# A change to a kernel

A Trainium2 kernel in raw Bass. Each change is traced through the code before it is run; then its result is given, and at the end why.

## The inputs

From the reference program:

~~~python
kernel_name = 'mk_gps_d1_gnn_r32_6f88d7'
~~~

The reference program's inputs, by name, type and shape:

~~~text
x: float32 [625, 256]
src: int32 [20625]
dst: int32 [20625]
edge_attr_64: float32 [20625, 64]
L0_gnn_Wn: float32 [3, 256, 256]
L0_gnn_bn: float32 [3, 256]
L0_gnn_We: float32 [3, 64, 256]
L0_gnn_be: float32 [3, 256]
L0_gnn_Wc: float32 [3, 512, 256]
L0_gnn_bc: float32 [3, 256]
L0_gnn_gamma: float32 [3, 256]
L0_gnn_beta: float32 [3, 256]
L0_mix_t: float32 [4]
L0_mix_w_qkv: float32 [256, 384]
L0_mix_mem_kv: float32 [2, 4, 32, 4]
L0_mix_w_out: float32 [128, 256]
L0_mix_b_out: float32 [256]
L0_mix_g_out: float32 [256]
L0_mix_g_pre: float32 [256]
L0_ffn_w1s: float32 [255, 256]
L0_ffn_b1s: float32 [255]
L0_ffn_w2s: float32 [255, 256, 256]
L0_ffn_b2s: float32 [255, 256]
~~~

## The kernel

This version passes the check below. Parts that the changes do not touch are left out, as marked.

~~~python
import numpy as np
import concourse.bass as bass
from concourse import mybir
from contextlib import ExitStack
F32 = mybir.dt.float32
BF16 = mybir.dt.bfloat16
F16 = mybir.dt.float16
I32 = mybir.dt.int32
ALU = mybir.AluOpType
ACT = mybir.ActivationFunctionType
AX = mybir.AxisListType
N = 625
D = 256
TP = 128
NT = 5
R = NT * TP
LAST = N - 4 * TP
DE = 64
EP = 125
EC = 5
NG = 20625 // (EP * EC)
RB = 8
ERB, ERG = 4, 3
WD = 25
NWD = 25
JW = WD * NT
E_AT, E_STEP = 3202, 191
NL = 3
H, DH, MEM = 4, 32, 4
HID = H * DH
LEVELS = 8
NODES = 2 ** LEVELS - 1
LEAVES = 2 ** (LEVELS - 1)
WIN = 128
NW = 5
RING = 32
PAIRS = RING // 2
NLHS = 3
EPS_LN = 1e-5
EPS_NORM = 1e-12
SORTED = range(1, LEVELS)
UNITS = [0] + [2 ** l + NW - 1 for l in SORTED]
BASE = [sum(UNITS[:l]) for l in range(LEVELS + 1)]
U = BASE[-1]
COLS = [slice(BASE[l], BASE[l + 1]) for l in range(LEVELS)]
HALF = ((0, 512), (512, R))
class Chain:
    def __init__(self, eng, sem):
        self.eng, self.sem, self.n = eng, sem, 0
    def __call__(self, ins):
        ins.then_inc(self.sem, 1)
        self.n += 1
    def wait(self):
        self.eng.wait_ge(self.sem, self.n)
def rows(i):
    return TP if i < NT - 1 else LAST
def graph_layer(nc, x, src, dst, edge, Wn, bn, We, be, Wc, bc, gamma, beta, w_qkv, mem_kv, w_out, b_out, g_out,
                g_pre, w1s, b1s, w2s, b2s, out):
    ctx = ExitStack()
    with ctx:
        def sem(name):
            return ctx.enter_context(nc.semaphore(name))
        def sb(name, shape, dt=F32):
            return ctx.enter_context(nc.sbuf_tensor(name, shape, dt))
        def part(region, at, p, *dims):
            n = int(np.prod(dims))
            names = "abcd"[:len(dims)]
            flat = region[0:p, at:at + n]
            if len(dims) == 1:
                return flat
            return flat.rearrange(f"p ({' '.join(names)}) -> p {' '.join(names)}", **dict(zip(names, dims)))
        def part16(region, at, p, dt, *dims):
            n = int(np.prod(dims))
            names = "abcd"[:len(dims)]
            flat = region[0:p, at:at + n // 2].bitcast(dt)
            if len(dims) == 1:
                return flat
            return flat.rearrange(f"p ({' '.join(names)}) -> p {' '.join(names)}", **dict(zip(names, dims)))
# ... lines 79 to 95 left out
        zeros_b = sb("zeros_b", [128, 512], BF16)
        below = sb("below", [128, 128], BF16)
        iota = sb("iota", [128, R], F16)
        row0 = sb("row0", [128, 1])
        kk = sb("kk", [128, U])
        mkv = sb("mkv", [HID, 2, MEM])
        mkvT = sb("mkvT", [MEM, 2, HID])
        thr = sb("thr", [NG, 28])
        lim = sb("lim", [NG, 2])
        cmp_i = sb("cmp_i", [NG, 2, 28])
        tw = sb("tw", [NG, 2, 2])
        tl = sb("tl", [NG, 5])
        over = sb("over", [NG, 4])
        tab_row = sb("tab_row", [1, 5, NG])
        tab_e = sb("tab_e", [1, 2, NG], I32)
        tab_any = sb("tab_any", [1, 1], I32)
        anyf = sb("anyf", [1, 1])
        idxT = sb("idxT", [EP, 3, EC, NG])
        stats = sb("stats", [128, NT, 6])
        mv = sb("mv", [128, NT, 2])
        rv = sb("rv", [128, 2, NT])
        rstd = sb("rstd", [128, NT])
        cnt = sb("cnt", [128, NT])
        rc = sb("rc", [128, NT])
        rch = sb("rch", [128, NT])
        cols = sb("cols", [128, NT, LEVELS])
        colp = sb("colp", [128, NT, LEVELS, 3], BF16)
        colr = sb("colr", [128, NT, LEVELS])
        rank_low = sb("rank_low", [128, NT])
        rank = sb("rank", [128, NT])
        rowid = sb("rowid", [128, NW])
        F4 = sb("F4", [128, LEVELS, NW - 1])
        nid = sb("nid", [128, U])
        lhs = sb("lhs", [128, NLHS, 2, WIN])
        reg_q = sb("reg_q", [128, 11740])
        reg_r = sb("reg_r", [128, 25768])
        reg_m = sb("reg_m", [128, 1218])
        bcr = part(reg_m, 0, 1, NL, D)
        vrow = part(reg_m, 768, 13, D)
        bd = part(reg_m, 1024, HID, HID)
        e65 = part(reg_m, 1152, 1, 66)
        er = part(reg_q, 0, EP, ERB * ERG, 2, EC * DE)
        qkv = part(reg_q, 7680, 128, NT, 3 * HID)
        qT = part(reg_q, 9600, HID, R)
        small = reg_q[:, 10240:11740]
        jhot = part16(reg_r, 0, EP, BF16, RB * EC, 2, 128)
        dhot = part16(reg_r, 5120, EP, BF16, RB * EC, 2 * TP)
        bhot = part16(reg_r, 10240, EP, BF16, RB * EC, 128)
        elo = part(reg_r, 12800, EP, RB, EC, 66)
        iota_w = part16(reg_r, 15440, 128, F16, NWD, 128)
        wn = part(reg_r, 17040, 128, 2, NL, D)
        wc = part(reg_r, 18576, 128, 4, NL, D)
        we = part(reg_r, 21648, DE, NL, D)
        wq = part(reg_r, 22416, 128, 2, 3 * HID)
        wo = part(reg_r, 23184, HID, D)
        w1 = part(reg_r, 23440, 128, 2, D)
        WnT = part(reg_r, 23952, 128, 2, 2, D)
        lhs_e = part(reg_r, 24976, 128, 2, NL, 66)
        lhs_n = part(reg_r, 25372, 128, 2, NL, 66)
        idxi = reg_r[0:NG, 5120:5120 + 2 * N].bitcast(I32).rearrange("p (j e) -> p j e", j=2)
        src_hi = reg_r[0:NG, 6370:6370 + N].bitcast(I32)
        idxf = part(reg_r, 6995, NG, 3, N)
        dst_f = part(reg_r, 8870, NG, N)
        wide_j = part16(reg_r, 0, EP, BF16, EC, NWD, 128)
        wide_d = part16(reg_r, 8000, EP, BF16, EC, R)
        wide_b = part16(reg_r, 9600, EP, BF16, EC, 128)
        key_all = part(reg_r, 9920, EP, 2, EC, NG)
        key_old = part(reg_r, 10250, EP, 2, EC, NG)
        bases = part(reg_r, 10580, EP, 2, NG)
        row_b = part(reg_r, 10646, 1, 2, NG)
        AT = part(reg_q, 0, 128, NT, R)
        sq = part(reg_q, 7680, 128, NT, D)
        z2 = part(reg_q, 3200, 128, NT, D)
        xhat = part(reg_q, 4480, 128, NT, D)
        y = part(reg_q, 5760, 128, NT, D)
        ET = part(reg_q, 7680, 66, R)
        rc_row = part(reg_q, 8320, 128, R)
        steps = part(reg_r, 17040, 128, NWD, 128)
        diag = part(reg_q, 8960, 128, NT, TP)
        E_sb = part(reg_q, 9600, 128, NT, 66)
        xf = part(reg_q, 10240, 128, NT, D)
        logit = part(reg_q, 0, 128, NT, 256)
        gw = part(reg_q, 1280, 128, NT, 256)
        path = part(reg_q, 3200, 128, NT, 256)
        root = part(reg_q, 4480, 128, NT, D)
        xp = part16(reg_r, 17040, 128, BF16, 3, NT, D)
        Pm = part16(reg_r, 18960, 128, BF16, NT, R)
        rb = part(reg_r, 20560, 128, NT, LEAVES)
        leafb = part16(reg_r, 21200, 128, BF16, NT, LEAVES)
        under = part16(reg_r, 21520, 128, BF16, NT, LEAVES)
        G4 = part(reg_r, 21840, 128, NW - 1, LEAVES)
        cmp = part(reg_r, 22352, 128, U, NW - 1)
        pos = part(reg_r, 23488, 128, NT, 256)
        xin_flat = xin[:, :, :].rearrange("p t d -> p (t d)")
        sel = xin_flat[0:3 * LEVELS, 0:512].bitcast(BF16).rearrange("p (q r) -> p q r", q=LEVELS)
        first = part(xin_flat, 512, 1, 2, U)
        W12_flat = W12[:, :, :, :].rearrange("p k l d -> p (k l d)")
        gwT = part(W12_flat, 0, 128, 2, R)
        xsT = part(W12_flat, 1280, 128, 2, R)
        leaf_rows = W12_flat[0:3 * LEVELS, 2560:2880].bitcast(BF16)
        win = part(reg_r, 24768, 128, U)
        pre = part(reg_r, 25050, 128, LEAVES)
        tab_pe = reg_m[0:1, 0:2 * U].bitcast(I32).rearrange("p (f u) -> p f u", f=2)
        tab_v = reg_m[0:1, 2 * U:3 * U].bitcast(I32)
        slotf = reg_m[0:1, 3 * U:4 * U].bitcast(I32)
        ring = part(reg_r, 0, 128, PAIRS, 2 * 2 * D)
        ring_flat = reg_r[:, 0:RING * 2 * D]
        xs = part(reg_q, 7680, 128, 2, 3 * R)
        nrow = reg_q[:, 0:3 * R].bitcast(I32)
        nleaf = reg_q[:, 3 * R:4 * R].bitcast(I32)
        PmT = part(reg_r, 17040, 128, NW, R)
        rank_row = part(reg_r, 20560, 128, R)
        rdiag = part(reg_r, 21200, 128, NT, TP)
        os_ = part(reg_q, 3200, 128, NW, D)
        fin = part(reg_q, 4480, 128, NT, D)
        ps = ctx.enter_context(nc.psum_tensor("ps", [128, 8, 512], F32))
        ps_flat = ps[:, :, :].rearrange("p b c -> p (b c)")
        in_idx, in_x, in_vec, in_we, in_bc, in_wq, in_mkv, in_wo, in_w1s, in_late = (
            sem(n) for n in ("in_idx", "in_x", "in_vec", "in_we", "in_bc", "in_wq", "in_mkv", "in_wo", "in_w1s",
                             "in_late"))
        in_w = [sem(f"in_w{l}") for l in range(NL)]
        in_er = [sem(f"in_er{b}") for b in range(ERB)]
        in_ring = [sem(f"in_ring{b}") for b in range(PAIRS)]
        s_out = sem("stored")
        v_chain, s_chain, g_chain = sem("v_chain"), sem("s_chain"), sem("g_chain")
        x_pad, made = sem("x_pad"), sem("made")
        MADE = {n: i + 1 for i, n in enumerate((
            "ident", "lhs", "e65", "ones", "thr", "iota", "iota_w", "below", "row0", "kk", "ones_b", "zeros_b", "bd",
            "lo_ones"))}
        idx_ready, p_idx, idx_T, tabs_e = sem("idx_ready"), sem("p_idx"), sem("idx_T"), sem("tabs_e")
        p_vec, lhs_cols, p_we, s_we = sem("p_vec"), sem("lhs_cols"), sem("p_we"), sem("s_we")
        p_wnT, s_wnT, p_raug, s_raug, p_w12, s_w12 = (sem(n) for n in (
            "p_wnT", "s_wnT", "p_raug", "s_raug", "p_w12", "s_w12"))
        var_r, s_rstd, xn_ready, p_xnT, s_hT, wq_ready = (sem(n) for n in (
            "var_r", "s_rstd", "xn_ready", "p_xnT", "s_hT", "wq_ready"))
        ss_ready, s_nrm, s16_ready, p_qkv, s_qkv = (sem(n) for n in ("ss_ready", "s_nrm", "s16_ready", "p_qkv", "s_qkv"))
        p_att, v_mkv, v_km, v_sub, s_exp = (sem(n) for n in ("p_att", "v_mkv", "v_km", "v_sub", "s_exp"))
        P_ATT = {n: i + 1 for i, n in enumerate(("mkv", "kT", "kmax", "context", "sums", "qT", "values"))}
# ... lines 234 to 250 left out
        p_sort, s_sort, p_rows, s_rows, p_spread, spread_read, xs_ready = (sem(n) for n in (
            "p_sort", "s_sort", "p_rows", "s_rows", "p_spread", "spread_read", "xs_ready"))
        lhs_full, used = sem("lhs_full"), sem("used")
        rdiag_ready, p_rr, s_rr, g_PmT, os_ready, p_fin, fin_ready = (sem(n) for n in (
            "rdiag_ready", "p_rr", "s_rr", "g_PmT", "os_ready", "p_fin", "fin_ready"))
        def high(ap):
            return ap.bitcast(BF16)[:, 1::2]
        def node_pair(n):
            return (n - 1) // 2
        def loads_of(p):
            return (in_ring[p % PAIRS], 16 * (p // PAIRS + 1))
        def er_loaded(g):
            b = g // ERG
            return (in_er[b % ERB], 32 * (b // ERB + 1))
        def registers(ap, engine, top):
            _, values = nc.values_load_multi_w_load_instructions(
                ap, engines=[engine], min_val=0, max_val=top,
                skip_runtime_bounds_check_because="tables of columns that are clamped where they are made")
            return values
        block = ctx.enter_context(nc.Block())
        def edge_block(e, b):
            g0, n = b * ERG, min(ERG, NG - b * ERG)
            s0 = (b % ERB) * ERG
            frm = edge[g0 * EC * EP:(g0 + n) * EC * EP, :].rearrange("(g p c) f -> p g (c f)", p=EP, c=EC)
            e.dma_start(er[0:112, s0:s0 + n, 0, :], frm[0:112]).then_inc(in_er[b % ERB], 16)
            e.dma_start(er[112:EP, s0:s0 + n, 0, :], frm[112:EP]).then_inc(in_er[b % ERB], 16)
        @block.sync
        def _(e):
# ... lines 279 to 301 left out
            e.wait_ge(tabs_e, 1)
            (again,) = registers(tab_any[0:1, 0:1], mybir.EngineType.SP, 1)
            e.wait_ge(edge_done, NG)
            with e.If(again > 0):
                with e.Fori(0, NG) as g:
                    e.wait_ge(w_done, g + 1)
                    frm = edge.rearrange("(g p c) f -> g p (c f)", p=EP, c=EC)
                    e.dma_start(er[0:112, 0:1, 0, :], frm[bass.ds(g, 1), 0:112, :].rearrange("g p f -> p g f")).then_inc(w_in, 16)
                    e.dma_start(er[112:EP, 0:1, 0, :], frm[bass.ds(g, 1), 112:EP, :].rearrange("g p f -> p g f")).then_inc(w_in, 16)
            def pair(p):
                e.dma_start(ring[:, p % PAIRS, :].rearrange("p (n c) -> p n c", n=2),
                            w2s[1 + 2 * p:3 + 2 * p].rearrange("n (p k) d -> p n (k d)", p=128)
                            ).then_inc(in_ring[p % PAIRS], 16)
            e.wait_ge(edges_end, 1)
            e.wait_ge(s_w1T, 1)
            for p in range((NODES - 1) // 2):
                if p >= PAIRS:
                    last = 2 * (p - PAIRS) + 2
                    l = (last + 1).bit_length() - 1
                    e.wait_ge(used, BASE[l] + last - (2 ** l - 1) + NW)
                pair(p)
            out_v = out[0:4 * TP, :].rearrange("(t p) d -> p t d", p=TP)
# ... lines 324 to 331 left out
        def _(e):
# ... lines 333 to 337 left out
            e.affine_select(out=ident[:, :], in_=ident[:, :], compare_op=ALU.not_equal, fill=1.0, base=0,
                            pattern=[[-1, 128]], channel_multiplier=1).then_inc(made, 1)
            c(e.memset(lhs_e, 0.0))
            e.memset(lhs_n, 0.0).then_inc(made, 1)
            c(e.memset(e65, 0.0))
            c.wait()
            e.memset(e65[:, 65:66], 1.0).then_inc(made, 1)
            e.memset(ones[:, :], 1.0).then_inc(made, 1)
            c(e.iota(thr[:, 0:24], [[WD, 24]], base=WD, channel_multiplier=0, allow_small_or_imprecise_dtypes=True))
            e.iota(thr[:, 24:28], [[TP, 4]], base=TP, channel_multiplier=0,
                   allow_small_or_imprecise_dtypes=True).then_inc(made, 1)
            e.iota(iota[:, :], [[1, R]], base=0, channel_multiplier=0,
                   allow_small_or_imprecise_dtypes=True).then_inc(made, 1)
            e.iota(iota_w, [[JW, NWD], [1, 128]], base=-1600, channel_multiplier=0,
                   allow_small_or_imprecise_dtypes=True).then_inc(made, 1)
            c(e.memset(below[:, :], 1.0))
            c.wait()
            e.affine_select(out=below[:, :], in_=below[:, :], compare_op=ALU.is_gt, fill=0.0, base=0,
                            pattern=[[1, 128]], channel_multiplier=-1).then_inc(made, 1)
            e.iota(row0[:, :], [[0, 1]], base=0, channel_multiplier=1,
                   allow_small_or_imprecise_dtypes=True).then_inc(made, 1)
            for l in SORTED:
                ins = e.iota(kk[:, COLS[l]], [[1, UNITS[l]]], base=0, channel_multiplier=0,
# ... lines 361 to 363 left out
                else:
                    ins.then_inc(made, 1)
            e.memset(ones_b[:, :], 1.0).then_inc(made, 1)
            e.memset(zeros_b[:, :], 0.0).then_inc(made, 1)
            c(e.memset(bd, 0.0))
            c.wait()
            for h in range(H):
# ... lines 371 to 374 left out
                else:
                    ins.then_inc(made, 1)
            e.wait_ge(made, MADE["bd"])
            c(e.memset(elo[:, :, :, 65:66], 0.0))
            e.memset(elo[:, :, :, 64:65], 1.0).then_inc(made, 1)
            def split(g):
                s = g % (ERB * ERG)
                e.wait_ge(*er_loaded(g))
                c(e.tensor_tensor(er[:, s, 1, :], er[:, s, 0, :], high(er[:, s, 0, :]), ALU.subtract))
                if g >= RB:
                    e.wait_ge(edge_done, g - RB + 1)
                c.wait()
                e.tensor_tensor(elo[:, g % RB, :, 0:DE], er[:, s, 1, :].rearrange("p (c f) -> p c f", c=EC),
                                high(er[:, s, 1, :]).rearrange("p (c f) -> p c f", c=EC),
                                ALU.subtract).then_inc(e_split, 1)
# ... lines 390 to 440 left out
            for w in range(NW):
                e.tensor_scalar(PmT[:, w, :], rank_row, rowid[:, w:w + 1], None, ALU.is_equal).then_inc(g_PmT, 1)
        @block.scalar
        def _(e):
# ... lines 445 to 448 left out
            e.dma_start(xin[112:LAST, NT - 1, :], x[4 * TP + 112:N, :]).then_inc(in_x, 16)
            e.dma_start(vrow[12:13, :], g_pre.unsqueeze(0)).then_inc(in_vec, 16)
            for r, v in enumerate((bn, be, gamma, beta)):
                e.dma_start(vrow[3 * r:3 * r + 3, :], v).then_inc(in_vec, 16)
            e.dma_start(wq, w_qkv.rearrange("(k p) d -> p k d", p=128)).then_inc(in_wq, 16)
            e.dma_start(mkv[:, :, :], mem_kv.rearrange("s h d m -> (h d) s m")).then_inc(in_mkv, 16)
            e.dma_start(bcr, bc.unsqueeze(0)).then_inc(in_bc, 16)
            def joint_hots(g):
                if g == 0:
                    e.wait_ge(idx_T, 1)
                    e.wait_ge(made, MADE["iota_w"])
                if g >= RB:
                    e.wait_ge(edge_done, g - RB + 1)
                for q in range(EC):
                    ins = e.activation(jhot[:, (g % RB) * EC + q, :, 0:JW + 1], iota_w[0:EP, 0:2, 0:JW + 1], ACT.Sign,
                                       scale=-1.0, bias=idxT[:, 1, q, g:g + 1])
                ins.then_inc(hot_j, 1)
            def combined(l):
                e.wait_ge(p_wnT, l + 1)
                e.copy(WnT[:, l % 2, :, :], ps[:, 6, :].rearrange("p (f k) -> p f k", f=2)).then_inc(s_wnT, 1)
                e.wait_ge(p_raug, l + 1)
                e.copy(rhs_aug[:, l, :], ps[0:66, 7, 0:D]).then_inc(s_raug, 1)
                for k in range(2):
                    e.wait_ge(p_w12, 2 * l + k + 1)
                    e.copy(W12[:, k, l, :], ps[:, 5, :]).then_inc(s_w12, 1)
            e.wait_ge(made, MADE["lhs"])
            e.wait_ge(p_we, 1)
            e.copy(lhs_e[:, :, :, 0:DE].rearrange("p f l c -> p l f c"),
# ... lines 477 to 532 left out
                def relu(i):
                    e.wait_ge(l_t, l * NT + i + 1)
                    for k in range(2):
                        ins = e.activation(hT[:, k, i * TP:(i + 1) * TP], ps[:, 5 + i % 3, k * TP:(k + 1) * TP], ACT.Relu,
                                           bias=vecT[:, k, 9 + l:10 + l], scale=vecT[:, k, 6 + l:7 + l])
                        if k == 0:
                            c(ins)
                        else:
                            ins.then_inc(l_hT, 1)
# ... lines 542 to 576 left out
            for i in range(NT):
                e.wait_ge(p_b2, min(i // 2 * 2 + 2, NT))
                e.copy(root[:, i, :], ps[:, 5 + i // 2, (i % 2) * D:(i % 2 + 1) * D]).then_inc(s_b2, 1)
            def sorted_tokens(m):
                k, (c0, c1) = m // 2, HALF[m % 2]
                e.wait_ge(p_sort, m + 1)
                e.copy(xsT[:, k, c0:c1], ps[:, (0, 1, 2, 7)[m], 0:c1 - c0]).then_inc(s_sort, 1)
# ... lines 584 to 593 left out
            e.wait_ge(used, U)
            e.copy(os_[:, 0:2, :], ps_flat[:, 0:2 * D].rearrange("p (w d) -> p w d", w=2)).then_inc(os_ready, 1)
        @block.vector
        def _(e):
# ... lines 598 to 606 left out
            c(e.scalar_tensor_tensor(out=idxf[:, 1, :], in0=dst_f, scalar=float(NT), in1=src_hi, op0=ALU.mult,
                                     op1=ALU.add))
            e.wait_ge(made, MADE["thr"])
            c.wait()
            for m in range(2):
# ... lines 612 to 649 left out
            c.wait()
            e.wait_ge(made, MADE["lhs"])
            c(e.tensor_tensor(lhs_e[:, :, :, DE:DE + 1].rearrange("p k l o -> p k (l o)"), vecT[:, :, 0:3], vecT[:, :, 3:6],
                              ALU.add))
# ... lines 654 to 656 left out
            for k in range(2):
                e.tensor_scalar(wq[:, k, :], wq[:, k, :], vecT[:, k, 12:13], None, ALU.mult).then_inc(wq_ready, 1)
            e.wait_ge(s_nrm, 1)
            c(e.tensor_scalar(small[:, 16:16 + NT], small[:, 16:16 + NT], EPS_NORM, float(1.0 / np.sqrt(D)), ALU.max,
# ... lines 661 to 671 left out
            def edge_hots(g):
                if g == 0:
                    e.wait_ge(idx_T, 1)
                    e.wait_ge(made, MADE["iota"])
                if g >= RB:
                    e.wait_ge(edge_done, g - RB + 1)
# ... lines 678 to 698 left out
            c.wait()
            e.tensor_scalar(small[:, 40:168], ident[:, :], km[:, 3:4], None, ALU.mult).then_inc(v_km, 1)
            qv = qkv[:, :, 0:HID].rearrange("p t (h d) -> p t h d", h=H)
            qs = small[:, 176:176 + NT * H]
# ... lines 703 to 722 left out
            edge_hots(4)
            e.wait_ge(made, MADE["bd"])
            e.wait_ge(p_att, P_ATT["sums"])
            e.tensor_tensor(small[:, 340:340 + HID], ps[:, 0, 0:HID], bd, ALU.mult).then_inc(v_ctx, 1)
# ... lines 727 to 729 left out
            e.wait_ge(v_ctx, 2)
            e.tensor_scalar(small[:, 480:480 + D], ps[:, 2, 0:D], small[:, 330:331], None, ALU.mult).then_inc(v_cw, 1)
            e.wait_ge(in_wo, 48)
            e.wait_ge(g_xx, 1)
# ... lines 734 to 789 left out
            c.wait()
            c(e.tensor_scalar(rch[:, :], rc[:, :], 0.5, None, ALU.mult))
            c.wait()
            e.tensor_tensor(diag, ident[:, :].unsqueeze(1).broadcast_to([128, NT, TP]),
                            rch[:, :].unsqueeze(2).broadcast_to([128, NT, TP]), ALU.mult).then_inc(rc_diag, 1)
            c(e.memset(E_sb[:, :, DE + 1:DE + 2], 1.0))
            e.tensor_tensor(E_sb[:, :, 0:DE + 1], E_sb[:, :, 0:DE + 1],
                            rc[:, :].unsqueeze(2).broadcast_to([128, NT, DE + 1]), ALU.mult).then_inc(E_ready, 1)
            c(e.memset(AT[:, :, N:R], 0.0))
            def count_window(q):
                n = min(4, NWD - 4 * q)
                of = steps[:, 4 * q:4 * q + n, :]
                if q < 6:
                    e.wait_ge(s_steps, q + 1)
                to = AT[:, :, 4 * q * WD:(4 * q + n) * WD].rearrange("p a (w d) -> p w d a", w=n)
                e.tensor_tensor(to, of[:, :, 0:JW].rearrange("p w (d a) -> p w d a", a=NT),
                                of[:, :, 1:JW + 1].rearrange("p w (d a) -> p w d a", a=NT),
                                ALU.subtract).then_inc(at_diff, 1)
            def scale_window(q):
                w = slice(4 * q * WD, min(4 * (q + 1) * WD, N))
                n = w.stop - w.start
                e.wait_ge(at_diff, q + 1)
                e.tensor_tensor(AT[:, :, w], AT[:, :, w], rc_row[:, w].unsqueeze(1).broadcast_to([128, NT, n]),
                                ALU.mult).then_inc(at_ready_v, 1)
            for q in range(7):
# ... lines 815 to 818 left out
            def layer_tile(l, i):
# ... lines 820 to 824 left out
                c.wait()
                c(e.tensor_scalar(rv[:, 0, i:i + 1], mv[:, i, 1:2], EPS_LN, None, ALU.add))
                c.wait()
                e.reciprocal(rv[:, 1, i:i + 1], rv[:, 0, i:i + 1]).then_inc(l_r, 1)
# ... lines 829 to 836 left out
            def tile_end(i):
                e.wait_ge(g_y, i + 1)
                e.scalar_tensor_tensor(out=acc[:, i, :], in0=y[:, i, :], scalar=0.0, in1=acc[:, i, :], op0=ALU.max,
                                       op1=ALU.add).then_inc(x1_ready, 1)
                e.wait_ge(x1_ready, i + 1)
                c(e.bn_stats(stats[:, i, :], acc[:, i, :]))
            def norm_end(i0, i1):
                c.wait()
                for i in range(i0, i1):
                    c(e.bn_aggr(mv[:, i, :], stats[:, i, :]))
                c.wait()
                c(e.tensor_scalar(rv[:, 0, i0:i1], mv[:, i0:i1, 1], EPS_LN, None, ALU.add))
                c.wait()
                e.reciprocal(rv[:, 1, i0:i1], rv[:, 0, i0:i1]).then_inc(l_r, 1)
                e.wait_ge(l_sq, NL * NT + (1 if i0 == 0 else 2))
                for i in range(i0, i1):
                    e.tensor_scalar(xf[:, i, :], acc[:, i, :], mv[:, i, 0:1], rstd[:, i:i + 1], ALU.subtract,
                                    ALU.mult).then_inc(xn_ready, 1)
# ... lines 855 to 865 left out
            e.wait_ge(lg_ready, NT)
            c(e.tensor_scalar(pos[:, :, 0:NODES], logit[:, :, 0:NODES], 0.0, None, ALU.is_gt))
            c(e.memset(path[:, :, 0:1], 1.0))
            for l in range(LEVELS - 1):
# ... lines 870 to 876 left out
                if l < LEVELS - 2:
                    c(ins)
                else:
                    ins.then_inc(path_ready, 1)
            leafm = path[:, :, LEAVES - 1:NODES]
            e.wait_ge(path_ready, 1)
            c(e.tensor_tensor(rb, leafm, iota[:, 0:LEAVES].unsqueeze(1).broadcast_to([128, NT, LEAVES]), ALU.mult))
            c.wait()
            c(e.tensor_reduce(out=cols[:, :, 0], in_=rb, axis=AX.X, op=ALU.add))
            c.wait()
            for i in range(NT):
                e.tensor_scalar(under[:, i, :], iota[:, 0:LEAVES], cols[:, i, 0:1], None,
                                ALU.is_gt).then_inc(under_ready, 1)
            e.wait_ge(p_pre, 1)
            e.tensor_copy(pre, ps[:, 2, 0:LEAVES]).then_inc(v_pre, 1)
            e.wait_ge(v_pre, 1)
            c(e.tensor_tensor(rb, leafm, pre.unsqueeze(1).broadcast_to([128, NT, LEAVES]), ALU.mult))
            c.wait()
            c(e.tensor_reduce(out=rank_low[:, :], in_=rb, axis=AX.X, op=ALU.add))
# ... lines 896 to 902 left out
            e.tensor_tensor(rank[:, :], rank[:, :], rank_low[:, :], ALU.add).then_inc(v_rank, 1)
            e.wait_ge(v_rank, 1)
            for i in range(NT):
                e.tensor_scalar(Pm[:, i, :], iota[:, :], rank[:, i:i + 1], None, ALU.is_equal).then_inc(v_Pm, 1)
            e.wait_ge(g_gw, 1)
            for l in SORTED:
                c(e.tensor_reduce(out=cols[:, :, l], in_=gw[:, :, 2 ** l - 1:2 ** (l + 1) - 1], axis=AX.X, op=ALU.add))
            c.wait()
            c(e.tensor_copy(colp[:, :, :, 0], cols[:, :, :]))
            c.wait()
            c(e.tensor_tensor(colr[:, :, :], cols[:, :, :], colp[:, :, :, 0], ALU.subtract))
            c.wait()
            c(e.tensor_copy(colp[:, :, :, 1], colr[:, :, :]))
            c.wait()
            e.tensor_tensor(colp[:, :, :, 2], colr[:, :, :], colp[:, :, :, 1], ALU.subtract).then_inc(colp_ready, 1)
            for w in range(1, NW):
                c(e.tensor_scalar(G4[:, w - 1, :], pre, float(w * WIN), None, ALU.is_le))
            c.wait()
            for l in SORTED:
                c(e.tensor_reduce(out=F4[:, l, :], in_=G4[:, :, LEAVES >> l::LEAVES >> l], axis=AX.X, op=ALU.add))
            c.wait()
            for w in range(1, NW):
                c(e.tensor_scalar(F4[:, 1:, w - 1], F4[:, 1:, w - 1], float(w), None, ALU.add))
            e.wait_ge(made, MADE["kk"])
            c.wait()
            for l in SORTED:
                c(e.tensor_tensor(cmp[:, COLS[l], :], kk[:, COLS[l]].unsqueeze(2).broadcast_to([128, UNITS[l], NW - 1]),
                                  F4[:, l, :].unsqueeze(1).broadcast_to([128, UNITS[l], NW - 1]), ALU.is_ge))
            c.wait()
            c(e.tensor_reduce(out=win, in_=cmp, axis=AX.X, op=ALU.add))
            c.wait()
            c(e.tensor_tensor(nid[:, :], kk[:, :], win, ALU.subtract))
            e.wait_ge(first_ready, 1)
            c(e.scalar_tensor_tensor(out=tab_v, in0=win[0:1, :], scalar=float(WIN), in1=first[:, 0, :], op0=ALU.mult,
                                     op1=ALU.add))
            c(e.tensor_scalar(tab_pe[:, 0, :], win[0:1, :], float(D), None, ALU.mult))
            c.wait()
            c(e.tensor_tensor(slotf, nid[0:1, :], first[:, 1, :], ALU.add))
            c.wait()
            e.tensor_scalar(tab_pe[:, 1, :], slotf, RING - 1, 9, ALU.bitwise_and,
                            ALU.logical_shift_left).then_inc(tabs_u, 1)
            e.wait_ge(p_spread, 1)
            e.wait_ge(s_gwT, NT)
            for n, (c0, c1) in enumerate(HALF):
                ins = e.tensor_copy(nleaf[:, c0:c1], ps[:, 3 + n, 0:c1 - c0])
                if n == 0:
                    c(ins)
                else:
                    ins.then_inc(spread_read, 1)
            e.wait_ge(spread_read, 1)
            e.wait_ge(s_sort, 4)
            e.wait_ge(tabs_u, 1)
            c.wait()
            def level_rows(l):
                b = l % 3
                c(e.tensor_scalar(nrow[:, b * R:(b + 1) * R], nleaf, LEVELS - 1 - l, None, ALU.logical_shift_right))
                e.wait_ge(p_spread, l + 1)
                for n, (c0, c1) in enumerate(HALF):
                    ins = e.tensor_tensor(xs[:, :, b * R + c0:b * R + c1], xsT[:, :, c0:c1],
                                          ps[:, (3, 5)[l % 2] + n, 0:c1 - c0].unsqueeze(1).broadcast_to([128, 2, c1 - c0]),
                                          ALU.mult)
                    if n == 0:
                        c(ins)
                    else:
                        ins.then_inc(spread_read, 1)
            level_rows(1)
            for l in SORTED:
                e.wait_ge(spread_read, l + 1)
                c.wait()
                for k in range(UNITS[l]):
                    u = BASE[l] + k
                    if u % 6 == 0:
                        offs = registers(tab_v[0:1, u:min(u + 6, U)], mybir.EngineType.DVE, 2 * R + 4 * WIN)
                    if u >= NLHS:
                        e.wait_ge(used, u - NLHS + 1)
                    e.scalar_tensor_tensor(out=lhs[:, u % NLHS, :, :],
                                           in0=nrow[:, bass.ds(offs[u % 6], WIN)].unsqueeze(1).broadcast_to([128, 2, WIN]),
                                           scalar=nid[:, u:u + 1], in1=xs[:, :, bass.ds(offs[u % 6], WIN)],
                                           op0=ALU.is_equal, op1=ALU.mult).then_inc(lhs_full, 1)
                    if k == 2 and l < LEVELS - 1:
                        level_rows(l + 1)
                    if k == 8 and l == LEVELS - 1:
                        e.tensor_tensor(rdiag, ident[:, :].unsqueeze(1).broadcast_to([128, NT, TP]),
                                        rank[:, :].unsqueeze(2).broadcast_to([128, NT, TP]), ALU.mult
                                        ).then_inc(rdiag_ready, 1)
            e.wait_ge(used, U)
            e.tensor_copy(os_[:, 2:, :], ps_flat[:, 2 * D:NW * D].rearrange("p (w d) -> p w d", w=NW - 2)
                          ).then_inc(os_ready, 1)
            e.wait_ge(g_acc, 2)
            for i in range(NT):
                e.wait_ge(p_fin, i + 1)
                e.tensor_tensor(fin[:, i, :], ps[:, 3 + i, 0:D], acc[:, i, :], ALU.add).then_inc(fin_ready, 1)
        @block.tensor
        def _(e):
            def mm(to, lhsT, rhs, start, stop):
                return e.matmul(to, lhsT, rhs, start=start, stop=stop, skip_group_check=True)
            def tr(to, frm, k):
                return e.transpose(to, frm, ident[0:k, 0:k])
            e.wait_ge(made, MADE["ident"])
            e.wait_ge(in_we, 16)
            for l in range(NL):
                for f in range(2):
                    ins = tr(ps[:, 7, (l * 2 + f) * DE:(l * 2 + f + 1) * DE], we[:, l, f * 128:(f + 1) * 128], DE)
            ins.then_inc(p_we, 1)
            e.wait_ge(in_vec, 80)
            for k in range(2):
                ins = tr(ps[:, 6, k * 13:(k + 1) * 13], vrow[:, k * 128:(k + 1) * 128], 13)
            ins.then_inc(p_vec, 1)
            e.wait_ge(idx_ready, 1)
            for j in range(3):
                for q in range(EC):
# ... lines 1014 to 1025 left out
            def combine(l):
                e.wait_ge(in_w[l], 32)
                if l == 0:
                    e.wait_ge(lhs_cols, 1)
                    e.wait_ge(s_we, 1)
                    e.wait_ge(in_bc, 16)
                    e.wait_ge(made, MADE["e65"])
                else:
                    e.wait_ge(s_wnT, l)
                    e.wait_ge(s_raug, l)
# ... lines 1036 to 1068 left out
            for i in range(NT):
                e.wait_ge(s_qkv, i + 1)
                to = ps[:, 2, i * TP:(i + 1) * TP] if i < 4 else ps[:, 3, 0:LAST]
                ins = tr(to, qkv[0:rows(i), i, HID:2 * HID], rows(i))
            ins.then_inc(p_att, 1)
            combine(1)
            e.wait_ge(v_km, 1)
            e.wait_ge(made, MADE["ones"])
            mm(ps[:, 4, 0:HID], ones[:, :], small[:, 40:168], True, True).then_inc(p_att, 1)
            e.wait_ge(s_exp, 3)
# ... lines 1079 to 1087 left out
            for i in range(NT):
                to = ps[:, 3, i * TP:(i + 1) * TP] if i < 4 else ps[:, 4, 0:TP]
                ins = tr(to, qkv[:, i, 0:HID], 128)
            ins.then_inc(p_att, 1)
# ... lines 1092 to 1103 left out
            for i in range(NT):
                if i >= 2:
                    e.wait_ge(v_mo, i - 1)
                mm(ps[:, i % 2, 0:D], qT[:, i * TP:(i + 1) * TP], small[:, 480:480 + D], True, True).then_inc(p_mo, 1)
            e.wait_ge(made, MADE["zeros_b"])
            e.wait_ge(s_w12, 2 * NL)
            e.wait_ge(s_raug, NL)
            e.wait_ge(s_w1T, 1)
            e.wait_ge(v_mo, NT)
            e.wait_ge(made, MADE["lo_ones"])
            for b in range(8):
                mm(ps[:, b, :], zeros_b[:, 0:128], zeros_b[:, :], True, True)
            for g in range(NG):
                if g % 3 == 0:
                    at_ws = registers(tab_e[0:1, 0, g:g + 3], mybir.EngineType.PE, (NWD - 2) * 128)
                    at_es = registers(tab_e[0:1, 1, g:g + 3], mybir.EngineType.PE, E_AT + (NT - 2) * E_STEP)
                at_w, at_e = at_ws[g % 3], at_es[g % 3]
                s, se = g % RB, g % (ERB * ERG)
                e.wait_ge(hot_d, g + 1)
                e.wait_ge(e_split, g + 1)
                for q in range(EC):
                    f = slice(q * DE, (q + 1) * DE)
                    for t in range(2):
                        lhsT = dhot[:, s * EC + q, t * TP:(t + 1) * TP]
                        two = ps_flat[:, bass.ds(at_e + t * E_STEP, 130)].rearrange("p (j c) -> p j c", j=2)
                        mm(two[:, :, 0:DE], lhsT, er[:, se, :, f].bitcast(BF16)[:, :, 1::2], False, False)
                        mm(ps_flat[:, bass.ds(at_e + t * E_STEP, DE + 1)], lhsT, high(elo[:, s, q, 0:DE + 1]), False, False)
                e.wait_ge(hot_b, g + 1)
                e.wait_ge(hot_j, g + 1)
# ... lines 1133 to 1160 left out
            def h_w2(l, tiles):
                for i in tiles:
                    if l == 0:
                        e.wait_ge(s_steps, i + 1)
                    else:
                        e.wait_ge(l_hT, (l - 1) * NT + i + 1)
                    for k in range(2):
                        ins = mm(ps[:, i, 0:D], hT[:, k, i * TP:(i + 1) * TP], W12[:, k, l, D:2 * D], k == 0, k == 1)
                    ins.then_inc(l_z2, 1)
# ... lines 1170 to 1175 left out
            for i in range(NT):
                to = ps[0:66, 7, i * TP:(i + 1) * TP] if i < 4 else ps[0:66, 6, 384:384 + TP]
                ins = tr(to, E_sb[:, i, :], 128)
            ins.then_inc(p_ET, 1)
            for l in range(NL):
                def back(i):
                    e.wait_ge(l_xh, l * NT + i + 1)
                    if i >= 3:
                        e.wait_ge(l_hT, l * NT + i - 2)
                    for k in range(2):
                        ins = tr(ps[:, 5 + i % 3, k * TP:(k + 1) * TP], xhat[:, i, k * 128:(k + 1) * 128], 128)
                    ins.then_inc(l_t, 1)
# ... lines 1188 to 1227 left out
            ins.then_inc(p_root, 1)
            e.wait_ge(made, MADE["ones_b"])
            e.wait_ge(s_leafb, 1)
            for i in range(NT):
                to = ps[:, 3, i * LEAVES:(i + 1) * LEAVES] if i < 4 else ps[:, 4, 0:LEAVES]
                for j in range(i):
                    mm(to, ones_b[:, :], leafb[:, j, :], j == 0, False)
# ... lines 1235 to 1252 left out
            def sort_tokens(m):
                k, (c0, c1) = m // 2, HALF[m % 2]
                for q in range(3):
                    for i in range(NT):
                        ins = mm(ps[:, (0, 1, 2, 7)[m], 0:c1 - c0], xp[:, q, i, k::2], Pm[:, i, c0:c1],
                                 q == 0 and i == 0, q == 2 and i == NT - 1)
                ins.then_inc(p_sort, 1)
            e.wait_ge(v_Pm, NT)
            e.wait_ge(x_rest, 2)
            e.wait_ge(s_gwT, NT)
            sort_tokens(0)
            sort_tokens(1)
            e.wait_ge(colp_ready, 1)
            e.wait_ge(s_b2, NT)
            for n, (c0, c1) in enumerate(HALF):
                for i in range(NT):
                    ins = mm(ps[0:3 * LEVELS, 5 + n, 0:c1 - c0], colp[:, i, :, :].rearrange("p q r -> p (q r)"),
                             Pm[:, i, c0:c1], i == 0, i == NT - 1)
            ins.then_inc(p_rows, 1)
            e.wait_ge(v_pre, 1)
            sort_tokens(2)
            sort_tokens(3)
            def spread(l):
                if l >= 2:
                    e.wait_ge(spread_read, l - 1)
                for n, (c0, c1) in enumerate(HALF):
                    ins = mm(ps[:, (3, 5)[l % 2] + n, 0:c1 - c0], sel[:, l, :], leaf_rows[:, c0:c1], True, True)
                ins.then_inc(p_spread, 1)
            e.wait_ge(s_rows, 1)
            e.wait_ge(sel_ready, 1)
            e.wait_ge(v_rank, 1)
            spread(0)
            spread(1)
            e.wait_ge(s_sort, 4)
            for b in range(3):
                mm(ps[:, b, :], zeros_b[:, 0:128], zeros_b[:, :], True, True)
            e.wait_ge(tabs_u, 1)
            seen = -1
            for l in SORTED:
                for k in range(UNITS[l]):
                    u = BASE[l] + k
                    if u % 6 == 0:
                        at_ws = registers(tab_pe[0:1, 0, u:min(u + 6, U)], mybir.EngineType.PE, (NW - 1) * D)
                        at_ns = registers(tab_pe[0:1, 1, u:min(u + 6, U)], mybir.EngineType.PE, (RING - 1) * 2 * D)
                    if k == 1 and l < LEVELS - 1:
                        spread(l + 1)
                    p = node_pair(2 ** l - 1 + min(k, 2 ** l - 1))
                    if p > seen:
                        e.wait_ge(*loads_of(p))
                        seen = p
                    e.wait_ge(lhs_full, u + 1)
                    at_w, at_n = at_ws[u % 6], at_ns[u % 6]
                    for h in range(2):
                        ins = mm(ps_flat[:, bass.ds(at_w, D)], lhs[:, u % NLHS, h, :],
                                 ring_flat[:, bass.ds(at_n + h * D, D)], False, False)
                    ins.then_inc(used, 1)
                    if k == 10 and l == LEVELS - 1:
                        e.wait_ge(rdiag_ready, 1)
                        mm(ps[:, 5, :], ones[:, :], rdiag[:, 0:4, :].rearrange("p t n -> p (t n)"), True, True)
                        mm(ps[:, 6, 0:TP], ones[:, :], rdiag[:, 4, :], True, True).then_inc(p_rr, 1)
            e.wait_ge(s_rr, 2)
            e.wait_ge(g_PmT, NW)
            e.wait_ge(os_ready, 2)
            for i in range(NT):
                for w in range(NW):
                    ins = mm(ps[:, 3 + i, 0:D], PmT[:, w, i * TP:(i + 1) * TP], os_[:, w, :], w == 0, w == NW - 1)
                ins.then_inc(p_fin, 1)
_INS = ["x", "src", "dst", "edge_attr_64", "L0_gnn_Wn", "L0_gnn_bn", "L0_gnn_We", "L0_gnn_be", "L0_gnn_Wc", "L0_gnn_bc",
        "L0_gnn_gamma", "L0_gnn_beta", "L0_mix_w_qkv", "L0_mix_mem_kv", "L0_mix_w_out", "L0_mix_b_out",
        "L0_mix_g_out", "L0_mix_g_pre", "L0_ffn_w1s", "L0_ffn_b1s", "L0_ffn_w2s", "L0_ffn_b2s"]
def kernel(**inputs):
    import numpy as _np
    import concourse.bacc as _bacc
    from concourse import mybir as _mybir
    from concourse.bass_utils import run_bass_kernel_spmd as _run
    nc = _bacc.Bacc("TRN2", target_bir_lowering=False, num_devices=1)
    arrays, args = {}, []
    for name in _INS:
        a = _np.ascontiguousarray(inputs[name])
        arrays[f"in_{name}_dram"] = a
        args.append(nc.dram_tensor(f"in_{name}_dram", a.shape, _mybir.dt.from_np(a.dtype), kind="ExternalInput").ap())
    out = nc.dram_tensor("out_0_dram", (N, D), F32, kind="ExternalOutput").ap()
    graph_layer(nc, *args, out)
    r = _run(nc, [arrays], core_ids=[0])
    return r.results[0]["out_0_dram"]
~~~

## The check

Each version is built for the chip and then run in the instruction-level simulator with its race detector on. The run must end, and the outputs must be finite and agree with the reference within bounds. A version can fail by a data race, a semaphore race, a deadlock, NaN or inf, wrong values, a read of memory that it has not written, or a refusal by the build. The simulator fills memory that was never written with NaN and refuses most reads of bytes that still belong to an earlier tile. The race detector takes semaphore waits and drains, with what follows from them, as order. Queue order serves between TensorE's matmuls and transposes, except in the row-tile case below; on another engine it does not order a compute instruction's write after an earlier compute instruction's read, whatever the distance. It also counts as data races, when nothing orders them, two engines on one PSUM bank and 32-partition quadrant, reads included; two matmuls from different row tiles of one tiling mode into one bank and quadrant; and two Pool instructions in which different Q7 cores both read or both write the same 16 partitions, the cores being counted from each operand's start partition. A wait on an engine's compute instruction covers its earlier compute instructions. Most reads of SBUF or PSUM bytes last written under another tensor's name are refused, padding included.

## Change 1, to the kernel above

~~~diff
--- before.py
+++ after.py
@@ -35,7 +35,8 @@
 NW = 5
 RING = 32
 PAIRS = RING // 2
-NLHS = 3
+NLHS = 7
+RU = 12
 EPS_LN = 1e-5
 EPS_NORM = 1e-12
 SORTED = range(1, LEVELS)
@@ -126,7 +127,8 @@
         rowid = sb("rowid", [128, NW])
         F4 = sb("F4", [128, LEVELS, NW - 1])
         nid = sb("nid", [128, U])
-        lhs = sb("lhs", [128, NLHS, 2, WIN])
+        tab_pe = sb("tab_pe", [1, U, 2], I32)
+        tab_v = sb("tab_v", [1, U], I32)
         reg_q = sb("reg_q", [128, 11740])
         reg_r = sb("reg_r", [128, 25768])
         reg_m = sb("reg_m", [128, 1218])
@@ -195,8 +197,7 @@
         leaf_rows = W12_flat[0:3 * LEVELS, 2560:2880].bitcast(BF16)
         win = part(reg_r, 24768, 128, U)
         pre = part(reg_r, 25050, 128, LEAVES)
-        tab_pe = reg_m[0:1, 0:2 * U].bitcast(I32).rearrange("p (f u) -> p f u", f=2)
-        tab_v = reg_m[0:1, 2 * U:3 * U].bitcast(I32)
+        lhs = part(reg_q, 5760, 128, NLHS, 2, WIN)
         slotf = reg_m[0:1, 3 * U:4 * U].bitcast(I32)
         ring = part(reg_r, 0, 128, PAIRS, 2 * 2 * D)
         ring_flat = reg_r[:, 0:RING * 2 * D]
@@ -933,13 +934,13 @@
             c.wait()
             c(e.tensor_tensor(nid[:, :], kk[:, :], win, ALU.subtract))
             e.wait_ge(first_ready, 1)
-            c(e.scalar_tensor_tensor(out=tab_v, in0=win[0:1, :], scalar=float(WIN), in1=first[:, 0, :], op0=ALU.mult,
+            c(e.scalar_tensor_tensor(out=tab_v[:, :], in0=win[0:1, :], scalar=float(WIN), in1=first[:, 0, :], op0=ALU.mult,
                                      op1=ALU.add))
-            c(e.tensor_scalar(tab_pe[:, 0, :], win[0:1, :], float(D), None, ALU.mult))
+            c(e.tensor_scalar(tab_pe[:, :, 0], win[0:1, :], float(D), None, ALU.mult))
             c.wait()
             c(e.tensor_tensor(slotf, nid[0:1, :], first[:, 1, :], ALU.add))
             c.wait()
-            e.tensor_scalar(tab_pe[:, 1, :], slotf, RING - 1, 9, ALU.bitwise_and,
+            e.tensor_scalar(tab_pe[:, :, 1], slotf, RING - 1, 9, ALU.bitwise_and,
                             ALU.logical_shift_left).then_inc(tabs_u, 1)
             e.wait_ge(p_spread, 1)
             e.wait_ge(s_gwT, NT)
@@ -971,8 +972,8 @@
                 c.wait()
                 for k in range(UNITS[l]):
                     u = BASE[l] + k
-                    if u % 6 == 0:
-                        offs = registers(tab_v[0:1, u:min(u + 6, U)], mybir.EngineType.DVE, 2 * R + 4 * WIN)
+                    if u % RU == 0:
+                        offs = registers(tab_v[0:1, u:min(u + RU, U)], mybir.EngineType.DVE, 2 * R + 4 * WIN)
                     if u >= NLHS:
                         e.wait_ge(used, u - NLHS + 1)
                     e.scalar_tensor_tensor(out=lhs[:, u % NLHS, :, :],
@@ -1291,9 +1292,9 @@
             for l in SORTED:
                 for k in range(UNITS[l]):
                     u = BASE[l] + k
-                    if u % 6 == 0:
-                        at_ws = registers(tab_pe[0:1, 0, u:min(u + 6, U)], mybir.EngineType.PE, (NW - 1) * D)
-                        at_ns = registers(tab_pe[0:1, 1, u:min(u + 6, U)], mybir.EngineType.PE, (RING - 1) * 2 * D)
+                    if u % RU == 0:
+                        at = registers(tab_pe[0:1, u:min(u + RU, U), :].rearrange("p u f -> p (u f)"),
+                                       mybir.EngineType.PE, (RING - 1) * 2 * D)
                     if k == 1 and l < LEVELS - 1:
                         spread(l + 1)
                     p = node_pair(2 ** l - 1 + min(k, 2 ** l - 1))
@@ -1301,7 +1302,9 @@
                         e.wait_ge(*loads_of(p))
                         seen = p
                     e.wait_ge(lhs_full, u + 1)
-                    at_w, at_n = at_ws[u % 6], at_ns[u % 6]
+                    at_w = nc.s_assert_within(at[2 * (u % RU)], 0, (NW - 1) * D,
+                                              skip_runtime_bounds_check_because="windows are clamped where they are made")
+                    at_n = at[2 * (u % RU) + 1]
                     for h in range(2):
                         ins = mm(ps_flat[:, bass.ds(at_w, D)], lhs[:, u % NLHS, h, :],
                                  ring_flat[:, bass.ds(at_n + h * D, D)], False, False)
~~~

### Trace

1. The diff, hunk by hunk.
- Constants: `NLHS` 3 → 7, new `RU = 12`.
- The tensor `lhs` is dropped; new tensors `tab_pe` [1, U, 2] I32 and `tab_v` [1, U] I32.
- The views `tab_pe`, `tab_v` in `reg_m` are dropped; `lhs` becomes `part(reg_q, 5760, 128, NLHS, 2, WIN)`.
- Vector table writes go to `tab_v[:, :]`, `tab_pe[:, :, 0]`, `tab_pe[:, :, 1]`; `tabs_u` unchanged.
- Vector unit loop: registers loaded every `RU` units; the index `offs[u % 6]` is not changed; `used` wait and slot follow `NLHS`.
- Tensor unit loop: one load of up to 24 registers every `RU` units.
- `at_w = at[2 * (u % RU)]` with an asserted bound, `at_n = at[2 * (u % RU) + 1]`.

2. Sizes. `UNITS` = [0, 6, 8, 12, 20, 36, 68, 132], so `BASE` = [0, 0, 6, 14, 26, 46, 82, 150, 282] and U = 282. This agrees with `win` at 24768 ending at `pre`, 25050. SBUF loses 3·2·128·4 = 3072 bytes per partition and gains 282·2·4 + 282·4 = 3384 bytes, a growth of 312 bytes. The total cannot be formed, since lines 79 to 95 are left out.

3. Extent of `lhs`. Seven slots of 256 words give `reg_q` words 5760..7552. The regions live in the unit loop are `nrow` 0..1920, `nleaf` 1920..2560 and `xs` 7680..11520. After it come `os_` 3200..4480 and `fin` 4480..5760. None meets 5760..7552. `root` is 4480..5760 and ends exactly where `lhs` starts.

4. Earlier users of words 5760..7552: `er` (0..7680) and `y` (5760..7040). Can a Vector write of `lhs` overtake their last access?
- `y` is read by Vector in `tile_end`, which does `.then_inc(x1_ready, 1)` and then `e.wait_ge(x1_ready, i + 1)`. That wait also follows `e.wait_ge(g_y, i + 1)`, so this write and this read of `y` are complete for Vector.
- `er` is read by TensorE in the edge loop and written by DMA and GpSimd before those matmuls. Vector waits `p_spread` ≥ 1 before the unit loop, on a TensorE instruction after the edge loop, and a wait covers the earlier ones. The split results were awaited by TensorE through `e_split`.
- The calls of `tile_end` and the second edge pass are left out.
Each slot is written whole, [128, 2, 128], before TensorE reads it behind `lhs_full`, and under the same tensor `reg_q`. No stale read arises.

5. Slot reuse with seven slots. Unit u writes slot u % 7 after `e.wait_ge(used, u - NLHS + 1)`. For u = 7: `used` ≥ 1, unit 0's matmuls done, slot 0 free. For u = 150: `used` ≥ 144, unit 143 done, 143 % 7 = 150 % 7 = 3. For u = 281: `used` ≥ 275, unit 274, slot 1 both times. The write after read is ordered.

6. Does the longer run-ahead close a cycle? Vector calls `level_rows(l + 1)` after unit k = 2 and waits `p_spread` ≥ l + 2. TensorE issues `spread(l + 1)` before unit k = 1, needing unit k = 0 (already written) and `spread_read` ≥ l, which Vector passed at the level's start. For l = 1: `spread(2)` waits `spread_read` ≥ 1, met by the `nleaf` copy. No cycle forms.

7. Banks of `spread`. `spread(l)` writes banks 3/4 or 5/6 and must follow the read of level l − 2. `spread_read` counts 1 for the `nleaf` copy (level 0) and l + 1 after `level_rows(l)`, so `spread_read` ≥ l − 1 is the read of level l − 2. The `rdiag` matmuls into banks 5 and 6 at unit 160 follow `rdiag_ready`, a Vector instruction after `level_rows(7)`. Both orders are independent of `NLHS`. The thirds of `xs` and `nrow` are read and written only by Vector; `c.wait()` at each level start covers the reads of earlier levels.

8. Tables. `tab_pe[0, u, 0]` = win·256 and `tab_pe[0, u, 1]` = (slot & 31) << 9; the flattened `p (u f)` order puts them at 2j and 2j + 1, matching the indices. All 564 words are written before `tabs_u`; the first column is behind `c.wait()`. `tab_v` is also behind `c.wait()`, and Vector waits `tabs_u` before loading. Strided I32 writes to one SBUF partition are element-aligned. The last load, u = 276, covers 6 units: 12 values for TensorE, top index 2·5 + 1 = 11; 6 values for Vector, top index 281 % 6 = 5. No index overruns. `at_w` ≤ 4·256 = 1024, inside its asserted bound.

9. Register counts. TensorE now loads 24 values at once where it held 12; Vector loads 12 where it held 6. On how many registers an engine has or one load may fill, the Trainium skill does not say. A refusal at build stays possible, but no printed line shows it.

10. The Vector index. The load runs at `u % RU == 0` and fills `offs[j]` = `tab_v[u0 + j]`, j = 0..11. The use still reads `nrow[:, bass.ds(offs[u % 6], WIN)]` and `xs[:, :, bass.ds(offs[u % 6], WIN)]`. Does unit u get its own offset?
- u = 0..5: `offs[0..5]` = `tab_v[0..5]`, right.
- u = 6: no reload, `offs[0]` = `tab_v[0]` instead of `tab_v[6]`.
- u = 7..11: `tab_v[1..5]`. u = 12..17 are right again.
- u = 150: 150 % 12 = 6, reads `tab_v[144]`, a unit of level 6, while 150 is the first of level 7.
- u = 276..281: right.
Every unit with u % 12 ≥ 6, 138 of 282, uses the offset of unit u − 6.

11. What that does. `tab_v` = win·128 + `first[:, 0, :]`. The writer of `first` is left out, but the bound `2 * R + 4 * WIN` and `b = l % 3` show the offset is the level's third plus the window. Unit 6 (level 2, third 2, offset 1280 + window) reads unit 0's place in third 1: level 1's node ids and level 1's gated tokens, compared with level 2's `nid`. Within a level, the window of u − 6 differs from that of u wherever a window boundary lies between them. TensorE still accumulates into its own `at_w` with its own weights, so tokens of one window land in another window's rows, or a node's tokens are missed.

12. Could the wrong offset fail in another way first? Unit u − 6 is in the same or the previous level, since every level has at least 6 units. The previous level's third (l − 1) % 3 is fully written and is not the one `level_rows(l + 1)` fills, (l + 1) % 3. It is rewritten by `level_rows(l + 2)`, after the `c.wait()` at the start of level l + 1. That wait is on a chain instruction of `level_rows(l + 1)`, issued after k = 2 only. The cross-level reads at k = 3..5 (u = 9..11, for instance) come later. The rewrite in level l + 1 follows unit k = 2 there, whose `used` wait (u = 16: `used` ≥ 10) covers units through 9; then `p_spread` ≥ l + 3 is on a TensorE instruction issued after `lhs_full` ≥ `BASE[l + 1]` + 1, which covers all of level l's reads. The offsets stay in bounds and the data finite.

13. Weighing. The moved `lhs`, the ring waits and the tables close. A register refusal would come first but rests on nothing printed; `reg_q` accesses in left-out lines are unseen. The stale modulus of step 10 is certain on every schedule and corrupts about half the tree's units with finite numbers. The forecast is a run that ends with wrong values.

Verdict before the run: it gives wrong values (chance of passing: 4 in 100).

### Result

The version failed with a data race.

~~~text
RaceCondition: Single-core race (core 0)
WRITE(reg_q) without proper synchronization with prior op READ(reg_q) which is DVE instruction #631, but this WRITE is only synchronized with DVE instructions through #630.
Prior Instruction I-2236 : DVE TensorScalarPtr wait:S[used]>=4 out=[dt.float32@reg_q_set+6528:[[11740, 128], [1, 256]]] in=[dt.int32@reg_q_set:R[DVE_tmp_2203][[11740, 128], [0, 2], [1, 128]], dt.float32@nid_set+10:[[282, 128], [1, 1]], dt.float32@reg_q_set:R[DVE_tmp_2209][[11740, 128], [1920, 2], [1, 128]]] op0=AluOpType.is_equal reverse0=False op1=AluOpType.mult reverse1=False apply_transpose=False is_tensor_scalar_addr=False is_scalar_tensor_tensor=True is_tensor_tensor_scan=False negate_second_output=False  update:S[lhs_full]++1
Current Instruction I-2326 : DVE TensorScalarPtr out=[dt.int32@reg_q_set+640:[[11740, 128], [1, 640]]] in=[dt.int32@reg_q_set+1920:[[11740, 128], [1, 640]], 3] op0=AluOpType.logical_shift_right reverse0=False op1=AluOpType.bypass reverse1=False apply_transpose=False is_tensor_scalar_addr=False is_scalar_tensor_tensor=False is_tensor_tensor_scan=False negate_second_output=False  update:S[v_chain]++1
~~~

## Trying a fix

Step 10 names the stale modulus. `nid_set+10` and output 6528 (slot 3) mark unit 10, which reads `tab_v[4]`'s third, 640..1280. `level_rows(4)` rewrites that third behind `used` ≥ 10, which reaches only unit 9. Both reads need `offs[u % RU]`.

~~~diff
--- before.py
+++ after.py
@@ -978,6 +978,6 @@
                         e.wait_ge(used, u - NLHS + 1)
                     e.scalar_tensor_tensor(out=lhs[:, u % NLHS, :, :],
-                                           in0=nrow[:, bass.ds(offs[u % 6], WIN)].unsqueeze(1).broadcast_to([128, 2, WIN]),
-                                           scalar=nid[:, u:u + 1], in1=xs[:, :, bass.ds(offs[u % 6], WIN)],
+                                           in0=nrow[:, bass.ds(offs[u % RU], WIN)].unsqueeze(1).broadcast_to([128, 2, WIN]),
+                                           scalar=nid[:, u:u + 1], in1=xs[:, :, bass.ds(offs[u % RU], WIN)],
                                            op0=ALU.is_equal, op1=ALU.mult).then_inc(lhs_full, 1)
                     if k == 2 and l < LEVELS - 1:
~~~

Unit 10 then reads level 2's third, 1280..1920, while `level_rows(4)` writes 640..1280. That third's rightful readers, level 1's units, precede `level_rows(3)`, whose chain increment is awaited when level 3 starts. No space or register is added, and the build already accepted the larger loads. A later conflict over the moved `lhs` in a left-out line remains possible, but its seven slots were already written before the reported write, so passing is likely. Chance of passing: 92 in 100.

The patched version passed the check.

The pass confirms that the two index edits suffice in the simulator; the patched version was not run on a chip. It bears out the race and the numerical agreement together, without separating them. The patch cures the fault: each unit takes its own offset, no wait is added, and the seven slots and wide loads stay. Loading Vector's registers every 6 units again would also fit, but would give up that part of the change.

## Why change 1 failed

By the check's description, queue order off TensorE does not order a compute instruction's write after an earlier compute instruction's read. Before the change, the third that `level_rows(4)` rewrites was last read by units 0..5, which the chain and `spread_read` waits cover. The reported race needs the deeper ring as well: with `NLHS = 3`, unit 16 would wait for `used` ≥ 14, which covers units 10 and 11.

On a chip, units whose stale offset differs from their own would give wrong values (not run). The Trainium skill describes VectorE's queue as strict FIFO.

The trace in hindsight. Step 10 found the stale modulus; step 12 followed it to the rewrite and closed it wrongly: "then `p_spread` ≥ l + 3 is on a TensorE instruction issued after `lhs_full` ≥ `BASE[l + 1]` + 1, which covers all of level l's reads." It assumed that this wait precedes both writes of `level_rows`. In the printed code `c(e.tensor_scalar(nrow[:, b * R:(b + 1) * R], ...))` stands before `e.wait_ge(p_spread, l + 1)`, so the wait guards `xs` only. The step's own numbers showed the gap: cross-level reads at u = 9..11, `used` ≥ 10 covering through unit 9, leaving units 10 and 11 open.

Step 7's "`c.wait()` at each level start covers the reads of earlier levels" is false: it reaches only k = 2 of the previous level. Step 13's wrong values come from the same fault, absent from the patched version; the race was reported first. Step 13's "corrupts about half the tree's units" overstates: by step 11's own reading, a unit in the same level and window as unit u − 6 still gets its right offset, so in level 7 at most 30 of the 66 stale units go wrong (6 across the level boundary, at most 6 at each of 4 window boundaries).

To carry over. When a read lands in another section of a rotating buffer, through a stale register index or otherwise, find the next write to that section and count only the waits that stand before that write in the code. Deepening a slot ring lowers what its `used` wait covers, so recount the last unit it reaches.
